# A change to a kernel

A Trainium2 kernel in Tile for eight cores. Each change is traced through the code before it is run; then its result is given, and at the end why.

## The inputs

From the reference program:

~~~python
kernel_name = 'mk_adj_resnorm_d1_adj_r2_9a4d7a'
_drawn_inputs = setup_float32
def setup_float32(seed: int=0):
    np.random.seed(seed)
    _w = jnp.asarray
    def _rec_inputs():
        import jax
        import jax.numpy as jnp
        _gk = jax.random.key(0)
        x = -0.0005207 + 1.001 * jax.random.normal(jax.random.fold_in(_gk, 1), (8, 1024, 64), jnp.float32)
        _a = jax.random.bernoulli(jax.random.fold_in(_gk, 2), 0.0078125, (1024, 1024))
        _a = jnp.logical_or(_a, jnp.swapaxes(_a, -1, -2))
        _a = jnp.logical_or(_a, jnp.eye(1024, dtype=bool))
        _af = _a.astype(jnp.float32)
        _af = _af * jax.random.uniform(jax.random.fold_in(_gk, 3), (1024, 1024), jnp.float32, 0.05, 1)
        adj = _af
        return (x, adj)
    x, adj = _rec_inputs()
    def _L0_gnn_setup():
        import jax, jax.numpy as jnp
        import numpy as np
        B, N, C_IN, C_OUT = (16, 1024, 64, 64)
        key = jax.random.key(0)
        ks = jax.random.split(key, 7)
        scale = 1.0 / np.sqrt(C_IN)
        return {'x': jax.random.normal(ks[0], (B, N, C_IN), dtype=jnp.float32), 'adj': jax.random.uniform(ks[1], (N, N), dtype=jnp.float32), 'Wq': jax.random.normal(ks[2], (C_OUT, C_IN), dtype=jnp.float32) * scale, 'bq': jax.random.normal(ks[3], (C_OUT,), dtype=jnp.float32) * scale, 'Wk': jax.random.normal(ks[4], (C_OUT, C_IN), dtype=jnp.float32) * scale, 'bk': jax.random.normal(ks[5], (C_OUT,), dtype=jnp.float32) * scale, 'Wv': jax.random.normal(ks[6], (C_OUT, C_IN), dtype=jnp.float32) * scale}
    _L0_gnn_all = _L0_gnn_setup()
    _L0_gnn_in = {k: v for k, v in _L0_gnn_all.items() if k in ('Wq', 'bq', 'Wk', 'bk', 'Wv')}
    del _L0_gnn_all
    return {'x': x, 'adj': adj, 'L0_gnn_Wq': _L0_gnn_in['Wq'], 'L0_gnn_bq': _L0_gnn_in['bq'], 'L0_gnn_Wk': _L0_gnn_in['Wk'], 'L0_gnn_bk': _L0_gnn_in['bk'], 'L0_gnn_Wv': _L0_gnn_in['Wv']}
def setup_float32(seed=0):
    import zlib
    import numpy as np
    out = dict(_drawn_inputs(seed))
    spreads = {}
    factors = {}
    for name, (base, spread) in spreads.items():
        noise = np.random.default_rng([zlib.crc32(name.encode()), seed]).standard_normal(out[name].shape)
        drawn = base * np.exp(spread * noise) if base else spread * noise
        out[name] = jnp.asarray(drawn.astype(out[name].dtype))
    for name, factor in factors.items():
        out[name] = (out[name] * factor).astype(out[name].dtype)
    return out
def setup_inputs():
    return {k: jnp.asarray(v).astype(jnp.bfloat16) for k, v in setup_float32(0).items()}
~~~

## The kernel

This version passes the check below.

~~~python
from concourse import bass, mybir
from concourse.replica_groups import get_dma_mask_from_physical, logical_to_physical_core_id
from concourse.libnrt import PhysicalAddress
BF = mybir.dt.bfloat16
F32 = mybir.dt.float32
ALU = mybir.AluOpType
ACT = mybir.ActivationFunctionType
AX = mybir.AxisListType
ENG = mybir.EngineType
def input_shard_spec():
    return {}
def route_to_rank0(arm):
    dst = logical_to_physical_core_id(arm.logical - arm.logical % 8)
    return PhysicalAddress.from_phys(dst), get_dma_mask_from_physical(arm.pa.phys, dst)
def batch_of(rank):
    return rank & 1 | (rank & 2) << 1 | (rank & 4) >> 1
def kernel(tc, ins, outs):
    nc = tc.nc
    LIMIT = 1e30
    VECTOR_SUMS = (0, 1, 4)
    out = outs[0]
    x, adj = ins["x"], ins["adj"]
    wq_d, wk_d, wv_d, bk_d = (ins["L0_gnn_" + n] for n in ("Wq", "Wk", "Wv", "bk"))
    groups = [list(range(8))]
    with (
        tc.sbuf_pool(name="sb", bufs=1) as sb,
        tc.psum_pool(name="ps_s", bufs=3) as ps_s,
        tc.psum_pool(name="ps_m", bufs=2) as ps_m,
    ):
        xb = sb.tile([128, 8, 64], BF, name="xb")
        adjr = sb.tile([128, 1024], BF, name="adjr")
        X = sb.tile([128, 8, 8, 64], BF, name="X")
        w = sb.tile([128, 3, 64], BF, name="w")
        bk = sb.tile([128, 1], BF, name="bk")
        nc.scalar.dma_start(out=w[0:64, 1], in_=wq_d[:, :])
        adj_v = adj.rearrange("(p r) k -> r p k", r=8)
        for arm in tc.SwitchCoreId([ENG.SP], n=128):
            rank = arm.logical % 8
            nc.sync.dma_start(out=xb[:], in_=x[batch_of(rank)].rearrange("(p t) c -> p t c", t=8))
            nc.sync.dma_start(out=w[0:64, 0], in_=wk_d[:, :])
            nc.sync.dma_start(out=bk[0:64], in_=bk_d[:].unsqueeze(1))
            nc.sync.dma_start(out=adjr[:], in_=adj_v[rank])
        for i in (0, 2, 1, 3):
            b = batch_of(2 * i)
            nc.sync.dma_start(out=X[:, 2 * i:2 * i + 2], in_=x.rearrange("b (p t) c -> p b t c", t=8)[:, b:b + 2])
        ident = sb.tile([128, 128], BF, name="ident")
        nc.gpsimd.memset(ident[:], 0.0)
        nc.gpsimd.affine_select(out=ident[:], in_=ident[:], compare_op=ALU.not_equal, fill=1.0,
                                base=0, pattern=[[-1, 128]], channel_multiplier=1)
        cen = sb.tile([64, 64], BF, name="cen")
        nc.gpsimd.memset(cen[:], -1.0 / 64)
        nc.gpsimd.affine_select(out=cen[:], in_=cen[:], compare_op=ALU.not_equal, fill=63.0 / 64,
                                base=0, pattern=[[-1, 64]], channel_multiplier=1)
        cen2 = sb.tile([128, 128], BF, name="cen2")
        nc.gpsimd.memset(cen2[:], 0.0)
        nc.gpsimd.memset(cen2[0:64, 0:64], -1.0 / 64)
        nc.gpsimd.memset(cen2[64:128, 64:128], -1.0 / 64)
        nc.gpsimd.affine_select(out=cen2[:], in_=cen2[:], compare_op=ALU.not_equal, fill=63.0 / 64,
                                base=0, pattern=[[-1, 128]], channel_multiplier=1)
        sq = [sb.tile([128, 4, 65], F32, name=f"sq{h}") for h in range(2)]
        for h in range(2):
            nc.gpsimd.memset(sq[h][:, :, 64], 1e-5)
        nc.gpsimd.dma_start(out=w[0:64, 2], in_=wv_d[:, :])
        wvc = sb.tile([128, 128], BF, name="wvc")
        nc.gpsimd.memset(wvc[:], 0.0)
        warm = sb.tile([128, 512], BF, name="warm")
        ones = sb.tile([128, 128], BF, name="ones")
        nc.gpsimd.memset(ones[:], 1.0)
        M = sb.tile([128, 128], BF, name="M")
        gb = sb.tile([128, 1], F32, name="gb")
        xT = sb.tile([128, 512], BF, name="xT")
        gT = sb.tile([128, 1024], BF, name="gT")
        aT = sb.tile([128, 8, 128], BF, name="aT")
        tsend = sb.tile([128, 8, 64], BF, name="tsend")
        tT = sb.tile([128, 2, 128], BF, name="tT")
        td = sb.tile([128, 4, 64], BF, name="td")
        flat = [sb.tile([128, 256], F32, name=f"flat{h}") for h in range(2)]
        eps = sb.tile([128, 1], F32, name="eps")
        nc.gpsimd.memset(eps[:], 1e-5)
        tlast = sb.tile([128, 64], F32, name="tlast")
        trecv = sb.tile([128, 8, 64], BF, name="trecv")
        P = sb.tile([128, 8, 1024], BF, name="P")
        nmax = sb.tile([128, 8], F32, name="nmax")
        rsum = sb.tile([128, 8], F32, name="rsum")
        rinv = sb.tile([128, 8], F32, name="rinv")
        ts = sb.tile([128, 8, 64], BF, name="ts")
        copy = sb.tile([128, 1024], BF, name="copy")
        junk = sb.tile([128, 1024], BF, name="junk")
        S = {}
        def scores(r):
            if r not in S:
                S[r] = ps_s.tile([128, 1024], F32, tag="S", name="S")
            at = 128 * (0, 1, 4, 5, 2, 3, 6, 7)[r]
            for h in range(2):
                rows = slice(64 * h, 64 * h + 64)
                nc.tensor.matmul(S[r][:, 512 * h:512 * h + 512], lhsT=gT[rows, at:at + 128], rhs=xT[rows, :],
                                 start=True, stop=True)
        def rowmax(r):
            nc.vector.tensor_reduce(nmax[:, r:r + 1], S[r][:, 0:128], axis=AX.X, op=ALU.max, negate=True)
        def exps(r):
            nc.scalar.activation(P[:, r], S[r][:], ACT.Exp, bias=nmax[:, r:r + 1],
                                 accum_out=None if r in VECTOR_SUMS else rsum[:, r:r + 1])
        def rowsum(r):
            nc.vector.tensor_scalar(out=junk[:], in0=P[:, r], scalar1=1.0, scalar2=0.0, op0=ALU.mult, op1=ALU.add,
                                    accum_out=rsum[:, r:r + 1])
        def scale(eng, r):
            eng.tensor_scalar(out=ts[:, r], in0=trecv[:, r], scalar1=rinv[:, r:r + 1], scalar2=None, op0=ALU.mult)
        def norm(eng, r0, r1):
            nc.vector.reciprocal(rinv[:, r0:r1], rsum[:, r0:r1])
            for r in range(r0, r1):
                scale(eng, r)
        def pv(r, last=3, lhs=ts, rhs=None):
            for h in range(2):
                nc.tensor.matmul(U[64 * h:64 * h + 64, :], lhsT=lhs[:, r], rhs=(P[:, r] if rhs is None else rhs)[:, 512 * h:512 * h + 512],
                                 start=r == 0, stop=r == last)
        with tc.manual_schedule(engines={ENG.PE, ENG.Activation, ENG.DVE}):
            nc.scalar.preload_act_table_set("natural_log_exp_and_others")
            nc.vector.memset(warm[:], 0.0)
            pz = ps_m.tile([128, 512], F32, tag="m", name="pz")
            def fill(dst, n, cols=512):
                for _ in range(n):
                    nc.tensor.matmul(dst[:, 0:cols], lhsT=warm[:, 0:128], rhs=warm[:, 0:cols], start=True, stop=True)
            fill(pz[:], 5)
            fill(pz[:], 1, 192)
            px = [ps_s.tile([128, 2, 512], BF, tag="S", name=f"px{i}") for i in range(2)]
            def transpose_x(i):
                for t in range(4):
                    half = slice(64 * (t // 2), 64 * (t // 2) + 64)
                    nc.tensor.transpose(px[i][half, 0, 128 * (t % 2):128 * (t % 2) + 128], xb[:, 4 * i + t], ident[:])
                nc.vector.tensor_copy(out=xT[:, 256 * i:256 * i + 256], in_=px[i][:, 0, 0:256])
            transpose_x(0)
            pm = ps_s.tile([128, 2, 512], F32, tag="S", name="pm")
            for h in range(2):
                half = slice(64 * h, 64 * h + 64)
                nc.tensor.matmul(pm[half, 0, 0:64], lhsT=w[0:64, 0], rhs=w[0:64, 1], start=True, stop=True)
            nc.scalar.copy(M[:].rearrange("p (a b) -> p a b", a=2), pm[:, 0, 0:64].unsqueeze(1).broadcast_to([128, 2, 64]))
            transpose_x(1)
            for h in range(2):
                half = slice(64 * h, 64 * h + 64)
                nc.tensor.matmul(pm[half, 1, 0:1], lhsT=w[0:64, 1], rhs=bk[0:64], start=True, stop=True)
            nc.scalar.copy(gb[:], pm[:, 1, 0:1])
            fill(pz[:], 1, 192)
            pg0 = ps_m.tile([128, 512], F32, tag="m", name="pg0")
            nc.tensor.matmul(pg0[:, 0:128], lhsT=M[0:64, :], rhs=xT[0:64, 0:128], start=True, stop=True)
            nc.vector.tensor_scalar(out=gT[:, 0:128], in0=pg0[:, 0:128], scalar1=gb[:], scalar2=None, op0=ALU.add)
            pg = [ps_s.tile([128, 512], F32, tag="S", name=f"pg{i + 1}") for i in range(2)]
            nc.tensor.matmul(pg[0][:, 0:384], lhsT=M[0:64, :], rhs=xT[0:64, 128:512], start=True, stop=True)
            nc.tensor.matmul(pg[1][:], lhsT=M[64:128, :], rhs=xT[64:128, :], start=True, stop=True)
            nc.vector.tensor_scalar(out=gT[:, 128:512], in0=pg[0][:, 0:384], scalar1=gb[:], scalar2=None, op0=ALU.add)
            nc.scalar.activation(gT[:, 512:1024], pg[1][:], ACT.Identity, bias=gb[:])
            nc.tensor.matmul(pg0[:, 128:256], lhsT=gT[0:64, 0:128], rhs=xT[0:64, 0:128], start=True, stop=True)
            nc.vector.tensor_reduce(nmax[:, 0:1], pg0[:, 128:256], axis=AX.X, op=ALU.max, negate=True)
            scores(0)
            ad = adjr[:].rearrange("p (q t) -> p t q", t=8)
            pa = []
            def transpose_adj(i):
                pa.append(ps_m.tile([128, 4, 128], BF, tag="m", name=f"pa{i}"))
                for t in range(4):
                    nc.tensor.transpose(pa[i][:, t], ad[:, 4 * i + t], ident[:])
            exps(0)
            scores(1)
            rowmax(1)
            scores(2)
            exps(1)
            transpose_adj(0)
            rowmax(2)
            rowsum(0)
            nc.vector.tensor_copy(out=aT[:, 0:4], in_=pa[0][:])
            transpose_adj(1)
            nc.vector.tensor_copy(out=aT[:, 4:8], in_=pa[1][:])
            pt = [ps_m.tile([128, 512], F32, tag="m", name=f"pt{i}") for i in range(2)]
            part = [slice(0, 6), slice(6, 8)]
            def tmat(i):
                for t in range(8):
                    nc.tensor.matmul(pt[i][:, 0:64 * (part[i].stop - part[i].start)], lhsT=aT[:, t], rhs=X[:, part[i], t, :],
                                     start=t == 0, stop=t == 7)
            def evacuate_t(i):
                nc.vector.tensor_copy(out=tsend[:, part[i]].rearrange("p r f -> p (r f)"),
                                      in_=pt[i][:, 0:64 * (part[i].stop - part[i].start)])
            scores(3)
            rowmax(3)
            exps(2)
            scores(4)
            rowsum(1)
            rowmax(4)
            exps(3)
            tmat(0)
            nc.vector.reciprocal(rinv[:, 0:1], rsum[:, 0:1])
            nc.vector.tensor_scalar(out=copy[:], in0=P[:, 0], scalar1=rinv[:, 0:1], scalar2=None, op0=ALU.mult)
            evacuate_t(0)
            scores(5)
            rowmax(5)
            tmat(1)
            evacuate_t(1)
            with tc.collective(replica_groups=groups, shared_outs=[trecv[:]], sems=1) as cc:
                inc = cc.remote_dma_broadcast_einops(trecv[:], tsend[:], remote_sem=cc.sems[0],
                                                     rearrange="R P S F -> S P R F")
                cc.wait_inc(cc.sems[0], inc, acquire=[trecv[:]])
            pw = ps_m.tile([128, 512], F32, tag="m", name="pw")
            for h in range(2):
                half = slice(64 * h, 64 * h + 64)
                nc.tensor.matmul(pw[half, 0:64], lhsT=w[0:64, 2], rhs=cen[:], start=True, stop=True)
            tt = ps_m.tile([128, 1024], BF, tag="m", name="tt")
            U = ps_m.tile([128, 512], F32, tag="m", name="U")
            tp = ps_m.tile([128, 4, 64], F32, tag="m", name="tp")
            halves = [slice(0, 64), slice(64, 128)]
            def residual(h):
                for c in range(2):
                    at = 128 * (2 * h + c)
                    for half in halves:
                        nc.tensor.matmul(po[h][half, c], lhsT=xT[:, at + half.start:at + half.stop], rhs=cen2[:],
                                         start=c == 0, stop=False, skip_group_check=True)
            for half in halves:
                nc.vector.tensor_copy(out=wvc[half, half], in_=pw[half, 0:64])
            scores(6)
            rowmax(6)
            exps(4)
            nc.vector.reciprocal(rinv[:, 1:4], rsum[:, 1:4])
            exps(5)
            scores(7)
            rowmax(7)
            exps(6)
            rowsum(4)
            po = [ps_s.tile([128, 2, 2, 64], F32, tag="S", name=f"po{h}") for h in range(2)]
            residual(0)
            for j in range(2):
                for i in range(2):
                    nc.tensor.transpose(tt[halves[i], 128 * j:128 * j + 128], trecv[:, 4 + 2 * j + i], ident[:])
            scale(nc.vector, 1)
            scale(nc.gpsimd, 2)
            scale(nc.vector, 3)
            nc.vector.tensor_copy(out=tT[:].rearrange("p j m -> p (j m)"), in_=tt[:, 0:256])
            pv(0, lhs=trecv, rhs=copy)
            pv(1)
            for j in range(2):
                for half in halves:
                    nc.tensor.matmul(tp[half, 2 * j:2 * j + 2].rearrange("p r f -> p (r f)"), lhsT=tT[:, j, half], rhs=wvc[:], start=True, stop=True)
            pv(2)
            pv(3)
            residual(1)
            exps(7)
            def direct(r, h):
                for c in range(2):
                    for l in range(2):
                        n = 512 * l + 128 * (2 * h + c)
                        nc.tensor.matmul(po[h][:, c, l], lhsT=P[:, r, n:n + 128], rhs=td[:, r - 4], start=False, stop=False, skip_group_check=True)
            def project(h):
                for c in range(2):
                    nc.tensor.matmul(po[h][:, c].rearrange("p l f -> p (l f)"), lhsT=uT[h][:, 128 * c:128 * c + 128], rhs=wvc[:],
                                     start=False, stop=False, skip_group_check=True)
            uT = [sb.tile([128, 256], BF, name=f"uT{h}") for h in range(2)]
            nc.vector.reciprocal(rinv[:, 4:7], rsum[:, 4:7])
            nc.vector.tensor_copy(out=tlast[:], in_=tp[:, 3])
            nc.vector.tensor_tensor(out=td[:, 0:3], in0=tp[:, 0:3], in1=rinv[:, 4:7].unsqueeze(2).broadcast_to([128, 3, 64]), op=ALU.mult)
            for r in range(4, 7):
                direct(r, 0)
            for h in range(2):
                nc.scalar.copy(uT[h][:], U[:, 256 * h:256 * h + 256])
            project(0)
            fine = sb.tile([128, 8], BF, name="fine")
            count = sb.tile([1, 1], mybir.dt.int32, name="count")
            safe = ps_s.tile([128, 1024], F32, tag="S", name="safe")
            nc.vector.reciprocal(rinv[:, 7:8], rsum[:, 7:8])
            nc.vector.tensor_scalar(out=fine[:], in0=rsum[:], scalar1=LIMIT, scalar2=None, op0=ALU.is_le)
            nc.vector.tensor_scalar(out=td[:, 3], in0=tlast[:], scalar1=rinv[:, 7:8], scalar2=None, op0=ALU.mult)
            direct(7, 0)
            nc.tensor.matmul(safe[:, 0:8], lhsT=ones[:], rhs=fine[:], start=True, stop=True)
            nc.vector.tensor_reduce(count[:], safe[0:1, 0:8], axis=AX.X, op=ALU.min)
            for r in range(4, 7):
                direct(r, 1)
            project(1)
            direct(7, 1)
            every = sb.tile([128, 2, 8, 256], BF, name="every")
            yo = [sb.tile([128, 256], BF, name=f"yo{h}") for h in range(2)]
            var = [sb.tile([128, 4], F32, name=f"var{h}") for h in range(2)]
            lnv = [sb.tile([128, 4], F32, name=f"lnv{h}") for h in range(2)]
            rstd = [sb.tile([128, 4], F32, name=f"rstd{h}") for h in range(2)]
            ov = out.rearrange("b (p h t) c -> h p b (t c)", h=2, t=4)
            with tc.collective(replica_groups=groups, shared_outs=[every[:]], sems=4) as cc:
                def squares(h):
                    return po[h][:].rearrange("p c l f -> p (c l) f")
                def square(h):
                    nc.scalar.activation(sq[h][:, :, 0:64], po[h][:].rearrange("p c l f -> p (c l) f"), ACT.Square, scale=0.125)
                    nc.vector.tensor_reduce(var[h][:], sq[h][:], axis=AX.X, op=ALU.add)
                def square_vector(h):
                    nc.scalar.activation(sq[h][:, 2:4, 0:64], po[h][:, 1], ACT.Square, scale=0.125)
                def square_scalar(h):
                    for l in range(2):
                        nc.scalar.activation(sq[h][:, l, 0:64], po[h][:, 0, l], ACT.Square, scale=0.125, accum_out=var[h][:, l:l + 1])
                    nc.scalar.activation(lnv[h][:, 0:2], var[h][:, 0:2], ACT.Ln, bias=eps[:])
                def reduce(h):
                    nc.vector.tensor_reduce(var[h][:, 2:4], sq[h][:, 2:4], axis=AX.X, op=ALU.add)
                    nc.scalar.activation(lnv[h][:, 2:4], var[h][:, 2:4], ACT.Ln)
                def rsqrt(h):
                    nc.scalar.activation(rstd[h][:], lnv[h][:], ACT.Exp, scale=-0.5)
                def output(eng, h, z):
                    eng.tensor_tensor(out=yo[h][:].rearrange("p (l c f) -> p c l f", l=2, c=2), in0=z,
                                      in1=rstd[h][:].rearrange("p (c l) -> p c l", c=2).unsqueeze(3).broadcast_to([128, 2, 2, 64]), op=ALU.mult)
                square_vector(0)
                square_scalar(0)
                reduce(0)
                square_vector(1)
                rsqrt(0)
                output(nc.vector, 0, po[0][:])
                square_scalar(1)
                reduce(1)
                rsqrt(1)
                output(nc.vector, 1, po[1][:])
                ok = nc.values_load(count[:], engines=[ENG.PE, ENG.Activation, ENG.Pool, ENG.DVE])
                with tc.If(ok < 128):
                    for r in range(8):
                        S[r] = safe
                        scores(r)
                        nc.vector.tensor_reduce(nmax[:, r:r + 1], safe[:], axis=AX.X, op=ALU.max, negate=True)
                        exps(r)
                        if r in VECTOR_SUMS:
                            rowsum(r)
                        norm(nc.vector, r, r + 1)
                        pv(r, last=7)
                    for h in range(2):
                        nc.scalar.copy(uT[h][:], U[:, 256 * h:256 * h + 256])
                        residual(h)
                        project(h)
                        square(h)
                        nc.scalar.activation(lnv[h][:], var[h][:], ACT.Ln)
                        rsqrt(h)
                        nc.vector.tensor_copy(out=flat[h][:], in_=po[h][:].rearrange("p c l f -> p (c l f)"))
                        output(nc.gpsimd, h, flat[h][:].rearrange("p (c l f) -> p c l f", c=2, l=2))
                for arm in tc.SwitchCoreId([ENG.Pool, ENG.SP], n=128):
                    rank = arm.logical % 8
                    if not rank:
                        cc.wait_entry_barrier(synchronizes=[every[:]])
                    if rank:
                        pa0, mask = route_to_rank0(arm)
                        b = batch_of(rank)
                        for h in range(2):
                            cc.remote_dma(every[:, h, b], yo[h][:], remote_sem=cc.sems[b // 4 * 2 + h],
                                          pid=pa0.pnc, routing_id=pa0.rid, dma_engine_mask=mask)
                    else:
                        n_inc = [0, 0]
                        for s in range(1, 8):
                            a = logical_to_physical_core_id(arm.logical + s)
                            n_inc[batch_of(s) // 4] += get_dma_mask_from_physical(a, arm.pa.phys).bit_count()
                        for h in range(2):
                            (nc.gpsimd if h else nc.sync).dma_start(out=ov[h][:, 0], in_=yo[h][:])
                            for k in range(2):
                                slots = slice(4 * k + (k == 0), 4 * k + 4)
                                cc.wait_inc(cc.sems[2 * k + h], n_inc[k], acquire=[every[:, h, slots]])
                                nc.sync.dma_start(out=ov[h][:, slots], in_=every[:, h, slots])
~~~

## The check

Each version is built for the chip and then run in the instruction-level simulator with its race detector on. The run must end, and the outputs must be finite and agree with the reference within bounds. A version can fail by a data race, a semaphore race, a deadlock, NaN or inf, wrong values, a read of memory that it has not written, or a refusal by the build. The simulator fills memory that was never written with NaN and refuses most reads of bytes that still belong to an earlier tile. Tile gives a tile its slot at its first write; tiles of one tag take their slots in the order in which the code first writes them, while other ready work may be reordered; a deadlock over slots is found when the kernel is built.

## Change 1, to the kernel above

~~~diff
--- before.py
+++ after.py
@@ -121,7 +121,7 @@
                 for _ in range(n):
                     nc.tensor.matmul(dst[:, 0:cols], lhsT=warm[:, 0:128], rhs=warm[:, 0:cols], start=True, stop=True)
             fill(pz[:], 5)
-            fill(pz[:], 1, 192)
+            fill(pz[:], 1, 160)
             px = [ps_s.tile([128, 2, 512], BF, tag="S", name=f"px{i}") for i in range(2)]
             def transpose_x(i):
                 for t in range(4):
@@ -135,11 +135,11 @@
                 nc.tensor.matmul(pm[half, 0, 0:64], lhsT=w[0:64, 0], rhs=w[0:64, 1], start=True, stop=True)
             nc.scalar.copy(M[:].rearrange("p (a b) -> p a b", a=2), pm[:, 0, 0:64].unsqueeze(1).broadcast_to([128, 2, 64]))
             transpose_x(1)
+            fill(pz[:], 1, 128)
             for h in range(2):
                 half = slice(64 * h, 64 * h + 64)
                 nc.tensor.matmul(pm[half, 1, 0:1], lhsT=w[0:64, 1], rhs=bk[0:64], start=True, stop=True)
             nc.scalar.copy(gb[:], pm[:, 1, 0:1])
-            fill(pz[:], 1, 192)
             pg0 = ps_m.tile([128, 512], F32, tag="m", name="pg0")
             nc.tensor.matmul(pg0[:, 0:128], lhsT=M[0:64, :], rhs=xT[0:64, 0:128], start=True, stop=True)
             nc.vector.tensor_scalar(out=gT[:, 0:128], in0=pg0[:, 0:128], scalar1=gb[:], scalar2=None, op0=ALU.add)
@@ -148,6 +148,9 @@
             nc.tensor.matmul(pg[1][:], lhsT=M[64:128, :], rhs=xT[64:128, :], start=True, stop=True)
             nc.vector.tensor_scalar(out=gT[:, 128:512], in0=pg[0][:, 0:384], scalar1=gb[:], scalar2=None, op0=ALU.add)
             nc.scalar.activation(gT[:, 512:1024], pg[1][:], ACT.Identity, bias=gb[:])
+            for h, dst in ((0, pz[:, 0:224]), (1, pg0[:, 256:480])):
+                rows = slice(64 * h, 64 * h + 64)
+                nc.tensor.matmul(dst, lhsT=warm[rows, 0:128], rhs=warm[rows, 0:224], start=True, stop=True)
             nc.tensor.matmul(pg0[:, 128:256], lhsT=gT[0:64, 0:128], rhs=xT[0:64, 0:128], start=True, stop=True)
             nc.vector.tensor_reduce(nmax[:, 0:1], pg0[:, 128:256], axis=AX.X, op=ALU.max, negate=True)
             scores(0)
~~~

### Trace

1. The diff in order.
   - Hunk 1: the second warm-up fill into `pz` goes from 192 to 160 columns.
   - Hunk 2a: a new `fill(pz[:], 1, 128)` follows `transpose_x(1)`.
   - Hunk 2b: the fill of 192 columns after `nc.scalar.copy(gb[:], ...)` goes.
   - Hunk 3: a loop of two matmuls of 224 columns. Trip h=0 reads `warm[0:64]` and writes `pz[:, 0:224]`. Trip h=1 reads `warm[64:128]` and writes `pg0[:, 256:480]`. Both tiles are tag "m" of `ps_m`, bufs=2.

2. Hunk 1. Does anyone read the columns no longer written? `pz` is written by `fill` and never read by any printed line. `warm` is zeroed whole by `nc.vector.memset(warm[:], 0.0)` first. Columns 0:160 lie inside 512. Nothing hangs on it.

3. Hunks 2a and 2b. Does the move disturb a neighbour? The added fill stands between the transposes into `px[1]` and the `pm[half, 1, 0:1]` matmuls, in its own bank. The removed fill signalled no consumer; `pg0` still takes its operands from `M` and `xT`, whose dependencies Tile draws itself. Closed.

4. Hunk 3, slots. Tag "m" is first written in the order pz, pg0, pa0, pa1. With two slots, pz and pg0 hold one each, and `pa0` needs pz's release. Does the late use of `pz` close a cycle? The last pz write now comes after the `pg1`/`pg2` matmuls, yet before `transpose_adj(0)`, which follows `scores(2)`. The pz write needs only `warm`. So pz is released before PE reaches `pa0`, and pg0 after the `nmax` reduce, before `pa1`. No deadlock over slots.

5. Operand legality. Stationary `warm[rows, 0:128]` is 64 x 128, moving `warm[rows, 0:224]` is 64 x 224, both BF16, out F32 128 x 224. Bytes in pg0: 256*4 = 1024 to 480*4 = 1920, within the 2048-byte bank. In pz 0 to 896. Legal.

6. Does `start=True` into pg0 spoil live data? The PSUM page of the Trainium skill states that the first matmul of a group clears written-bits over the bank, not data. Columns 0:128 are complete and read by the DVE add into `gT[:, 0:128]`; columns 128:256 come afterwards with their own start. No open accumulation there. Values survive.

7. DVE against PE on the pg0 bank. The add into `gT[:, 0:128]` reads `pg0[:, 0:128]`; the h=1 fill writes the same bank. These are two engines on one tile, so Tile orders the fill after that read. Closed.

8. PE against PE on the pg0 bank. In PE order: h=0 on rows 0:64 into pz; h=1 on rows 64:128 into pg0; then `nc.tensor.matmul(pg0[:, 128:256], lhsT=gT[0:64, 0:128], rhs=xT[0:64, 0:128], ...)` on rows 0:64 into pg0. The last two sit in different row tiles of one 64-row mode, writing all four quadrants of one bank. Does anything order them? The Trainium skill's PSUM page says different row tiles cannot access the same PSUM bank at once, that software must keep them apart, and that such writes raise a collision or give silently wrong sums. Its TensorE page says matmuls on different row groups run concurrently, with starts about 4 ns apart.

9. Run it: h=0 and h=1 stream 224 columns side by side. The pg0 matmul needs only row tile 0, free once h=0 has streamed, while h=1 is still finishing or draining into pg0. Its one cross-engine input is `gT[:, 0:128]`, produced by the DVE add that already finished before h=1 could write pg0 (step 7). That wait therefore says nothing about h=1. Between two TensorE instructions Tile gives queue order only, which is not enough across row tiles. Disjoint columns 256:480 and 128:256 do not help, as bank and quadrant are the unit.

10. Other pairs. The earlier pg0 matmul also used rows 0:64, and the DVE wait of step 7 stands between it and h=1. `pg[1]` on rows 64:128 against h=0 in pz: different banks. In `scores`, h selects banks 512 apart. So the new h=1 write is the only such meeting.

11. Forecast: slots, operands and values hold. The unordered pair is the h=1 fill and the following pg0 matmul, from two row tiles into one bank, expected to be reported as a PSUM bank conflict.

Verdict before the run: it fails with a data race (chance of passing: 14 in 100).

### Result

The version failed with a data race.

~~~text
concourse.bass_interp.WorkerRaceCondition: Worker process crashed during simulation: 2 (exit code 1), 4 (exit code 1), 5 (exit code 1), 6 (exit code 1), 7 (exit code 1), 8 (exit code 1)
Worker 2 raised bass_rust.PsumBankConflict: PSUM bank conflict (core 1): PE WRITE(pg0_705) and the earlier PE WRITE(pg0_705) both use PSUM bank 7, partitions 0-31, and nothing orders them: the earlier instruction is PE instruction #48 and engine PE is only synchronized with PE instructions through #40. PSUM collision: two Tensor Engine matmuls from different row tiles (stationary operands at SBUF partitions 64 and 0, tiling mode 64x128) write the same PSUM bank quadrant (partitions 0-127 and 0-127) without ordering. The PE array runs different row tiles of one tiling mode concurrently; on trn2 [cut]
Prior Instruction I-715 :  PE Matmult wait:S[DVE_88]>=4 out=[dt.float32@pg0_705_set+256:[[512, 128], [1, 224]]] in=[dt.bfloat16@warm_650_set+32768:[[512, 64], [1, 224]], dt.bfloat16@warm_650_set+32768:[[512, 64], [1, 128]]] start_tensor_calc=True stop_tensor_calc=True tile_size=(64, 128) tile_position=(64, 0) ldweights=False  layer=timed_kernel
Current Instruction I-716 :  PE Matmult out=[dt.float32@pg0_705_set+128:[[512, 128], [1, 128]]] in=[dt.bfloat16@xT_655_set:[[512, 64], [1, 128]], dt.bfloat16@gT_656_set:[[1024, 64], [1, 128]]] start_tensor_calc=True stop_tensor_calc=True tile_size=(64, 128) tile_position=(0, 0) ldweights=False  update:S[PE_88]+=2 layer=timed_kernel
Prior Instruction Traceback:
File "kernel.py", line 153, in kernel
nc.tensor.matmul(dst, lhsT=warm[rows, 0:128], rhs=warm[rows, 0:224], start=True, stop=True)
~~~

## Trying a fix

Step 9 found it: prior I-715, PE #48 at tile_position (64, 0), is the h=1 fill into `pg0`; I-716 at (0, 0) is the following `pg0[:, 128:256]` matmul. PE is synchronized only through #40. The repair must keep all `pg0` writes on rows 0:64; exchanging destinations supplies that.

~~~diff
--- before.py
+++ after.py
@@ -149,5 +149,5 @@
             nc.vector.tensor_scalar(out=gT[:, 128:512], in0=pg[0][:, 0:384], scalar1=gb[:], scalar2=None, op0=ALU.add)
             nc.scalar.activation(gT[:, 512:1024], pg[1][:], ACT.Identity, bias=gb[:])
-            for h, dst in ((0, pz[:, 0:224]), (1, pg0[:, 256:480])):
+            for h, dst in ((0, pg0[:, 256:480]), (1, pz[:, 0:224])):
                 rows = slice(64 * h, 64 * h + 64)
                 nc.tensor.matmul(dst, lhsT=warm[rows, 0:128], rhs=warm[rows, 0:224], start=True, stop=True)
~~~

All three `pg0` writers then use row tile 0, where queue order suffices, and both fills remain on separate banks. The new risk is `pz`: its neighbours in that bank, the earlier fills and later `pa0`, use all 128 rows, another tiling mode, while the message names row tiles of one mode. Slots keep their order, since `pz` is still last written before `pa0`. A pass is likely. Chance of passing: 89 in 100.

The patched version passed the check.

The pass confirms that the exchanged destinations raise no conflict, in `pg0` or `pz`; the patched version was not run on a chip. The patch cures the fault and keeps both 224-column fills. It gives up the first fill's freedom from the DVE read of `pg0`: h=0 now waits for it, and h=1 follows in PE order. "The repair must keep all `pg0` writes on rows 0:64" is too strong: a wait between the two writes would also serve.

## Why change 1 failed

The deciding rule is in the Trainium skill's PSUM page: different row tiles may not write one PSUM bank at once, and software must order them. Before the change both writers of `pg0` read rows 0:64, one row tile, so queue order was enough.

The pair is also a hazard on the chip: for such writes the same page measures error 1004 at four or more fp32 columns, and here the matmuls have 224 and 128. No chip run of this kernel is shown.

The trace in hindsight. The forecast was right. Steps 8 and 9 decided it, and step 7's order is borne out by the wait on DVE that the h=1 fill carries in the message.

Step 9 is false in "Its one cross-engine input is `gT[:, 0:128]`": the matmul also reads `xT[0:64, 0:128]`, which the DVE `tensor_copy` in `transpose_x` writes. That copy also comes before the h=1 fill, so it orders nothing more and the conclusion stands.

The byte ranges in step 5 recount correctly. The patched version keeps `pg0[:, 256:480]` as a fill target and passes with row tile 0 writing it, which agrees with step 8: the row tiles made the conflict, not the columns.

To carry over. When a matmul that uses only part of the rows is added, check the PE matmuls before and after it that write the same PSUM bank from another row tile of the same tiling mode: without a wait between them, disjoint columns and queue order do not make them safe.
